# A change to a kernel

A Trainium2 kernel in Tile for eight cores. Each change is traced through the code before it is run; then its result is given, and at the end why.

## The inputs

From the reference program:

~~~python
kernel_name = 'mk_sandwich_d1_jaxref_r8_5de0bf'
~~~

The reference program's inputs, by name, type and shape, before any split over the cores:

~~~text
L0_attn_x: bfloat16 [4, 1024, 128]
L0_attn_ln_g: bfloat16 [128]
L0_attn_ln_b: bfloat16 [128]
L0_attn_wq: bfloat16 [128, 1024]
L0_attn_bq: bfloat16 [1024]
L0_attn_wk: bfloat16 [128, 1024]
L0_attn_bk: bfloat16 [1024]
L0_attn_wv: bfloat16 [128, 1024]
L0_attn_bv: bfloat16 [1024]
L0_attn_w0: bfloat16 [1024, 128]
L0_attn_b0: bfloat16 [128]
L0_ffn_router_w: bfloat16 [8, 128]
L0_ffn_lora_down: bfloat16 [8, 16, 128]
L0_ffn_lora_up: bfloat16 [8, 128, 16]
~~~

## The kernel

This version passes the check below. Lines that stand in the diff are not repeated here, as marked.

~~~python
import concourse.bass as bass
import concourse.tile as tile
from concourse import mybir
from concourse.dve_ops import TENSOR_TENSOR_REDUCE_ADD_MIN
from concourse.kernels.custom_comms.operand import get_peer_info
from concourse.libnrt import PhysicalAddress
from concourse.replica_groups import logical_to_physical_core_id
BF = mybir.dt.bfloat16
F32 = mybir.dt.float32
U32 = mybir.dt.uint32
ALU = mybir.AluOpType
ACT = mybir.ActivationFunctionType
X = mybir.AxisListType.X
ET = mybir.EngineType
GROUPS = [list(range(8))]
# ... lines 16 to 22 stand in the diff
        "L0_attn_wq": (None, "hbm"),
        "L0_attn_wk": (None, "hbm"),
        "L0_attn_wv": (None, "hbm"),
        "L0_attn_bq": ("hbm",),
        "L0_attn_bk": ("hbm",),
    }
def _peer(arm, rank):
    phys = logical_to_physical_core_id(arm.logical - arm.logical % 8 + rank, arm.node_id_4)
    info = get_peer_info(arm.pa, PhysicalAddress.from_phys(phys, node_id=arm.node_id_4))
    return info.peer_pid, info.peer_routing_id, info.peer_dma_mask
def _engines_between(arm, src, dst):
    base = arm.logical - arm.logical % 8
# ... lines 35 to 45 stand in the diff
    es = contextlib.ExitStack()
    with es:
        cp = es.enter_context(tc.sbuf_pool(name="const", bufs=1))
        wp = es.enter_context(tc.sbuf_pool(name="work", bufs=2))
        jp = es.enter_context(tc.sbuf_pool(name="junkp", bufs=4))
        ptp = es.enter_context(tc.sbuf_pool(name="pt", bufs=6))
        ps_s = es.enter_context(tc.psum_pool(name="ps_s", bufs=4))
# ... lines 53 to 59 stand in the diff
        weffr = cp.tile([128, 2, 128], BF, name="weffr")
        x_sb = cp.tile([128, NB, 128], BF, name="x_sb")
        xv = x_d[0].rearrange("(t p) e -> p t e", p=128)
        wq = cp.tile([128, 512], BF, name="wq")
        wk = cp.tile([128, 512], BF, name="wk")
        wv = cp.tile([128, 512], BF, name="wv")
        small = cp.tile([128, 18], BF, name="small")
        w0 = cp.tile([128, 8, 128], BF, name="w0")
        b0b = cp.tile([128, 128], BF, name="b0b")
        x_own = cp.tile([128, 4, 128], BF, name="x_own")
        rw = cp.tile([8, 128], BF, name="rw")
# ... lines 71 to 85 stand in the diff
        emask = cp.tile([128, 8], F32, name="emask")
        epst = cp.tile([128, 2], F32, name="epst")
        kb = cp.tile([128, 4, 1024], BF, name="kb")
        qT = cp.tile([128, 4, 1024], BF, name="qT")
        kT = cp.tile([128, 4, 1024], BF, name="kT")
        qa = cp.tile([128, 4, 1024], BF, name="qa")
        ka = cp.tile([128, 4, 1024], BF, name="ka")
        va = cp.tile([128, NB, 8, 65], BF, name="va")
        smallf = cp.tile([128, 10], F32, name="smallf")
        ONES = 0x3F803F80
        nc.vector.memset(ident[:], 0.0)
        nc.vector.memset(epst[:, 0:1], EPS)
        nc.vector.memset(epst[:, 1:2], EPS * EPS)
        mhalf = cp.tile([128, 4], F32, name="mhalf")
        nc.vector.memset(mhalf[:], -0.5)
        nc.vector.memset(mask[:], 0.0)
        nc.vector.memset(maskT[:], 0.0)
        nc.gpsimd.affine_select(out=ident[:], in_=ident[:], compare_op=ALU.not_equal, fill=1.0,
                                base=0, pattern=[[-1, 128]], channel_multiplier=1)
        nc.gpsimd.affine_select(out=mask[:, 0:128], in_=mask[:, 0:128], compare_op=ALU.is_ge, fill=-1e30,
                                base=0, pattern=[[1, 128]], channel_multiplier=-1)
# ... lines 107 to 114 stand in the diff
        nc.gpsimd.memset(emask[:], 1.0)
        nc.gpsimd.affine_select(out=emask[:], in_=emask[:], compare_op=ALU.is_ge, fill=0.0,
                                base=0, pattern=[[-16, 8]], channel_multiplier=1)
        nc.gpsimd.affine_select(out=emask[:], in_=emask[:], compare_op=ALU.is_ge, fill=0.0,
                                base=15, pattern=[[16, 8]], channel_multiplier=-1)
        mv = cp.tile([128, NB, 2], F32, name="mv")
        lnv = cp.tile([128, NB], F32, name="lnv")
        rs = cp.tile([128, NB], F32, name="rs")
        zn = cp.tile([128, NB, 128], BF, name="zn")
        xnT = cp.tile([128, NB * 128], BF, name="xnT")
        xhb = cp.tile([128, 4, 128], F32, name="xhb")
        mvo = cp.tile([128, 4, 2], F32, name="mvo")
        own = cp.tile([128, 4, 128], F32, name="own")
        w0o = cp.tile([128, 4, 128], BF, name="w0o")
        weff = cp.tile([128, 128], BF, name="weff")
        rwT = cp.tile([128, 8], BF, name="rwT")
        luT = cp.tile([128, 128], BF, name="luT")
        coll = es.enter_context(tc.collective(replica_groups=GROUPS, sems=9,
                                              shared_outs=[r[:] for r in rcv] + [g[:] for g in gb] + [weffr[:]]))
        es.enter_context(tc.manual_schedule(engines={ET.PE, ET.Activation, ET.DVE}))
        def ln_stats(hh):
            ts = range(hh * 4, hh * 4 + 4)
            sts = []
            for t in ts:
                st = wp.tile([128, 6], F32, name="st", bufs=4)
                nc.vector.bn_stats(out=st[:], in_=x_sb[:, t])
                sts.append(st)
            for t, st in zip(ts, sts):
                nc.vector.bn_aggr(out=mv[:, t], in_=st[:])
            tsl = slice(hh * 4, hh * 4 + 4)
            nc.scalar.activation(out=lnv[:, tsl], in_=mv[:, tsl, 1], func=ACT.Ln, bias=epst[:, 1:2], scale=1.0 + EPS)
            nc.scalar.activation(out=rs[:, tsl], in_=lnv[:, tsl], func=ACT.Exp, scale=-0.5)
        def ln_apply(hh):
            pT = ps_m.tile([128, 4, 128], BF, name="pT", tag="m")
            for t in range(hh * 4, hh * 4 + 4):
                nc.vector.tensor_scalar(out=zn[:, t], in0=x_sb[:, t], scalar1=mv[:, t, 0:1], scalar2=rs[:, t:t + 1],
                                        op0=ALU.subtract, op1=ALU.mult)
# ... lines 152 to 259 stand in the diff
            hov = ho[i][:, g * 256:(g + 1) * 256].rearrange("p (h d) -> p h d", h=4)
            rz = wp.tile([128, 4], F32, name="rz")
            if i == ORDER[-1]:
# ... lines 263 to 360 stand in the diff
                    n = sum(_engines_between(arm, s, 0) for s in range(1, 8))
                    coll.wait_inc(coll.sems[4 + t], n, acquire=[gb[t][:, 1:8]])
                else:
                    p = _peer(arm, 0)
                    coll.remote_dma(gb[t][:, r], gb[t][:, 0], remote_sem=coll.sems[4 + t], pid=p[0], routing_id=p[1],
                                    dma_engine_mask=p[2])
            state.setdefault("stored", []).append(t)
        def store(t):
            ov = out_d[:, :, :].rearrange("b (t h p) e -> t h p b e", h=2, p=128)[t]
            for arm in tc.SwitchCoreId([ET.SP], n=128):
                if arm.logical % 8 == 0:
                    for h in range(2):
                        nc.sync.dma_start(out=ov[h], in_=gb[t][:].rearrange("p (b h) e -> h p b e", h=2)[h])
        def prep_late():
# ... lines 375 to 394 stand in the diff
            bias = cp.tile([128, 128], F32, name="bias")
            nc.vector.tensor_tensor(out=bias[:], in0=pb[:], in1=b0b[:], op=ALU.add)
            for s in (3, 0, 1, 2):
# ... lines 398 to 404 stand in the diff
            nc.vector.tensor_copy(out=rwT[:], in_=prw[:, 0:8])
            nc.vector.tensor_copy(out=luT[:], in_=prw[:, 8:136])
# ... lines 407 to 413 stand in the diff
            nc.vector.tensor_copy(out=lg[:], in_=plg[:])
            top = cp.tile([128, 8], F32, name="top")
            nc.vector.max(out=top[:], in_=lg[:])
            neg = cp.tile([128, 1], F32, name="neg")
# ... lines 418 to 440 stand in the diff
            nc.gpsimd.tensor_copy(out=weffr[:, 0], in_=weffs[:])
            for arm in tc.SwitchCoreId([ET.Pool], n=128):
                p = _peer(arm, (arm.logical % 8) ^ 1)
# ... lines 444 to 505 stand in the diff
~~~

## The check

Each version is built for the chip and then run in the instruction-level simulator with its race detector on. The run must end, and the outputs must be finite and agree with the reference within bounds. A version can fail by a data race, a semaphore race, a deadlock, NaN or inf, wrong values, a read of memory that it has not written, or a refusal by the build. The simulator fills memory that was never written with NaN and refuses most reads of bytes that still belong to an earlier tile. Tile gives a tile its slot at its first write; tiles of one tag take their slots in the order in which the code first writes them, while other ready work may be reordered; a deadlock over slots is found when the kernel is built. The race detector takes semaphore waits and drains, with what follows from them, as order. Queue order serves between TensorE's matmuls and transposes, except in the row-tile case below; on another engine it does not order a compute instruction's write after an earlier compute instruction's read, whatever the distance. It also counts as data races, when nothing orders them, two engines on one PSUM bank and 32-partition quadrant, reads included; two matmuls from different row tiles of one tiling mode into one bank and quadrant; and two Pool instructions in which different Q7 cores both read or both write the same 16 partitions, the cores being counted from each operand's start partition. A wait on an engine's compute instruction covers its earlier compute instructions. Most reads of SBUF or PSUM bytes last written under another tensor's name are refused, padding included.

## Change 1, to the kernel above

~~~diff
--- before.py
+++ after.py
@@ -16,7 +16,6 @@
 EPS = 1e-5
 NB = 8
 ORDER = (7, 6, 0, 1, 2, 3, 4, 5)
-LEAD = 0.85
 def input_shard_spec():
     return {
         "L0_attn_x": (("core_a", "core_b"), None, None),
@@ -35,11 +34,22 @@
     a, b = (PhysicalAddress.from_phys(logical_to_physical_core_id(base + r, arm.node_id_4), node_id=arm.node_id_4)
             for r in (src, dst))
     return bin(get_peer_info(a, b).peer_dma_mask).count("1")
+class Clock:
+    def __init__(self):
+        self.pe = self.dve = self.act = self.pool = 0.0
+        self.s = [0.0] * 4
+        self.si = 0
+        self.tp = [0.0] * 2
+        self.ti = 0
+        self.o = 0.0
+    def on(self, eng, ns, after=0.0):
+        t = max(getattr(self, eng), self.pe, after) + ns
+        setattr(self, eng, t)
+        return t
 def kernel(tc, ins, outs):
     nc = tc.nc
     x_d, out_d = ins["L0_attn_x"], outs[0]
-    pid = nc.partition_id()
-    half = nc.snap(pid % 2)
+    half_v = nc.vector.snap(nc.vector.partition_id() % 2)
     def col(d):
         return d[:].rearrange("(c p) -> p c", p=128)
     import contextlib
@@ -53,7 +63,7 @@
         ps_t = es.enter_context(tc.psum_pool(name="ps_t", bufs=2))
         ps_o = es.enter_context(tc.psum_pool(name="ps_o", bufs=1))
         ps_m = es.enter_context(tc.psum_pool(name="ps_m", bufs=1))
-        snd = [cp.tile([128, 128], BF, name=f"snd{t}") for t in range(4)]
+        snd = [cp.tile([128, 2, 128], BF, name=f"snd{t}") for t in range(4)]
         rcv = [cp.tile([128, 128], BF, name=f"rcv{t}") for t in range(4)]
         gb = [cp.tile([128, 8, 128], BF, name=f"gb{t}") for t in range(4)]
         weffs = cp.tile([128, 128], BF, name="weffs")
@@ -71,15 +81,15 @@
         ld = cp.tile([128, 128], BF, name="ld")
         lu = cp.tile([128, 8, 16], BF, name="lu")
         nc.sync.dma_start(out=x_sb[:, 4:8], in_=xv[:, 4:8])
-        nc.scalar.dma_start(out=small[:, 0:1], in_=col(ins["L0_attn_ln_g"]))
-        nc.scalar.dma_start(out=small[:, 1:2], in_=col(ins["L0_attn_ln_b"]))
-        nc.scalar.dma_start(out=x_sb[:, 0:4], in_=xv[:, 0:4])
+        nc.gpsimd.dma_start(out=small[:, 0:1], in_=col(ins["L0_attn_ln_g"]))
+        nc.gpsimd.dma_start(out=small[:, 1:2], in_=col(ins["L0_attn_ln_b"]))
+        nc.gpsimd.dma_start(out=small[:, 2:6], in_=col(ins["L0_attn_bq"]))
+        nc.gpsimd.dma_start(out=small[:, 6:10], in_=col(ins["L0_attn_bk"]))
+        nc.scalar.preload_act_table_set("natural_log_exp_and_others")
         nc.sync.dma_start(out=wq[:], in_=ins["L0_attn_wq"][:, :])
         nc.sync.dma_start(out=wk[:], in_=ins["L0_attn_wk"][:, :])
-        nc.scalar.dma_start(out=small[:, 2:6], in_=col(ins["L0_attn_bq"]))
-        nc.scalar.dma_start(out=small[:, 6:10], in_=col(ins["L0_attn_bk"]))
+        nc.sync.dma_start(out=x_sb[:, 0:4], in_=xv[:, 0:4])
         nc.sync.dma_start(out=wv[:], in_=ins["L0_attn_wv"][:, :])
-        nc.scalar.preload_act_table_set("natural_log_exp_and_others")
         ident = cp.tile([128, 128], BF, name="ident")
         mask = cp.tile([128, 1024], BF, name="mask")
         maskT = cp.tile([128, 128], BF, name="maskT")
@@ -107,8 +117,8 @@
         nc.gpsimd.affine_select(out=maskT[:], in_=maskT[:], compare_op=ALU.is_ge, fill=-1e30,
                                 base=0, pattern=[[-1, 128]], channel_multiplier=1)
         nc.gpsimd.tensor_copy(out=smallf[:, 0:2], in_=small[:, 0:2])
+        nc.gpsimd.tensor_copy(out=smallf[:, 2:10], in_=small[:, 2:10])
         nc.gpsimd.memset(kb[0:64].rearrange("p c n -> p (c n)").bitcast(U32), 0)
-        nc.gpsimd.tensor_copy(out=smallf[:, 2:10], in_=small[:, 2:10])
         nc.gpsimd.memset(kb[0:1].rearrange("p c n -> p (c n)").bitcast(U32), ONES)
         nc.gpsimd.memset(ka[64:65].rearrange("p c n -> p (c n)").bitcast(U32), ONES)
         nc.gpsimd.memset(va[:, :, :, 64:65], 1.0)
@@ -152,108 +162,115 @@
                 nc.tensor.transpose(pT[:, t - hh * 4], zn[:, t], ident[:])
             nc.scalar.activation(out=xnT[:, hh * 512:(hh + 1) * 512], in_=pT[:].rearrange("p t e -> p (t e)"),
                                  func=ACT.Identity, scale=smallf[:, 0:1], bias=smallf[:, 1:2])
-        def evac(on_act, out, in_, bias):
-            if on_act:
+        m = Clock()
+        done = set()
+        def less_busy():
+            return "act" if m.act <= m.dve + 100 else "dve"
+        def evac(eng, out, in_, bias):
+            if eng == "act":
                 nc.scalar.activation(out=out, in_=in_, func=ACT.Identity, bias=bias)
             else:
                 nc.vector.tensor_scalar(out=out, in0=in_, scalar1=bias, scalar2=None, op0=ALU.add)
-        def proj_qk(c, n, q_act, k_act):
+        def proj_qk(c, n):
             sl = slice(n * 512, (n + 1) * 512)
-            p = ps_s.tile([128, 512], F32, name="pq", tag="s")
-            nc.tensor.matmul(p[:], lhsT=wq[:, c * 128:(c + 1) * 128], rhs=xnT[:, sl], start=True, stop=True)
-            evac(q_act, qT[:, c, sl], p[:], smallf[:, 2 + c:3 + c])
-            p2 = ps_s.tile([128, 512], F32, name="pk", tag="s")
-            nc.tensor.matmul(p2[:], lhsT=wk[:, c * 128:(c + 1) * 128], rhs=xnT[:, sl], start=True, stop=True)
-            evac(k_act, kT[:, c, sl], p2[:], smallf[:, 6 + c:7 + c])
-            nc.sync.dma_start(out=qa[0:64, c, sl], in_=qT[0:64, c, sl])
-            nc.sync.dma_start(out=ka[0:64, c, sl], in_=kT[0:64, c, sl])
-            nc.sync.dma_start(out=kb[64:128, c, sl], in_=kT[64:128, c, sl])
+            for w, dst, b in ((wq, qT, 2), (wk, kT, 6)):
+                p = ps_s.tile([128, 512], F32, name="pqk", tag="s")
+                nc.tensor.matmul(p[:], lhsT=w[:, c * 128:(c + 1) * 128], rhs=xnT[:, sl], start=True, stop=True)
+                m.pe = max(m.pe, m.s[m.si]) + 266
+                eng = less_busy()
+                evac(eng, dst[:, c, sl], p[:], smallf[:, b + c:b + 1 + c])
+                m.s[m.si] = m.on(eng, 571 if eng == "act" else 658)
+                m.si = (m.si + 1) % 4
+            if c % 2:
+                cs = slice(c - 1, c + 1)
+                nc.sync.dma_start(out=ka[0:64, cs, sl], in_=kT[0:64, cs, sl])
+                nc.sync.dma_start(out=kb[64:128, cs, sl], in_=kT[64:128, cs, sl])
+                nc.sync.dma_start(out=qa[0:64, cs, sl], in_=qT[0:64, cs, sl])
+                for i in range(n * 4, n * 4 + 4):
+                    ready[i, c // 2] = max(m.act, m.dve) + 3500
+            done.add(("qk", c, n))
         def proj_v(j):
             p = ps_t.tile([128, 512], F32, name="pv", tag="tp")
             nc.tensor.matmul(p[:], lhsT=xnT[:, j * 128:(j + 1) * 128], rhs=wv[:], start=True, stop=True)
-            nc.scalar.copy(out=va[:, j, :, 0:64], in_=p[:].rearrange("p (h d) -> p h d", h=8))
+            m.pe = max(m.pe, m.tp[m.ti]) + 266
+            eng = less_busy()
+            (nc.scalar.copy if eng == "act" else nc.vector.tensor_copy)(
+                out=va[:, j, :, 0:64], in_=p[:].rearrange("p (h d) -> p h d", h=8))
+            m.tp[m.ti] = m.on(eng, 478 if eng == "act" else 598)
+            m.ti = 1 - m.ti
+            done.add(("v", j))
         nmb = {}
         nm1 = {}
+        ready = {}
         def visit(i, tiles):
             sps = []
-            for (c, hh, s, n) in tiles:
+            m.pe += 110
+            for k, (c, hh, s, n) in enumerate(tiles):
                 rows = slice(hh * 64, hh * 64 + 64)
                 sp = ps_s.tile([128, 512], F32, name="sp", tag="s")
                 nc.tensor.matmul(sp[:, 0:n], lhsT=qT[rows, c, i * 128:(i + 1) * 128],
                                  rhs=kT[rows, c, i * 128 + s:i * 128 + s + n], start=True, stop=True)
                 sps.append(sp)
+                if k % 2 == 0:
+                    m.pe = max(m.pe, m.s[m.si], m.s[(m.si + 1) % 4]) + n * 0.513 + 4
+                m.s[m.si] = m.on("dve", n * 1.04 + 73)
+                m.si = (m.si + 1) % 4
+            m.pe += 110
             w = (NB - i) * 128
             if i not in nmb:
-                nmb[i] = wp.tile([128, 8], BF, name="nmb")
+                nmb[i] = wp.tile([128, 8], BF, name="nmb", bufs=3)
                 nm1[i] = wp.tile([128, 8], F32, name="nm1") if w > 512 else None
             for sp, (c, hh, s, n) in zip(sps, tiles):
-                h = hh * 4 + c
+                h = c // 2 * 4 + hh * 2 + c % 2
                 last = s + n == w
                 junk = jp.tile([128, 512], BF, name="junk")
                 nc.vector.custom_op(TENSOR_TENSOR_REDUCE_ADD_MIN, out=junk[:, 0:n], in0=sp[:, 0:n],
                                     in1=mask[:, s:s + n], s0=3e38 if s == 0 else nm1[i][:, h:h + 1], s1=-1.0,
                                     accum_out=(nmb if last else nm1)[i][:, h:h + 1])
-        def finish_max(i):
+        def finish_max(i, hf):
             isl = slice(i * 128, (i + 1) * 128)
-            pm = ps_m.tile([8, 128], BF, name="pm", tag="m")
-            nc.tensor.transpose(pm[:], nmb[i][:], ident[:])
-            nmr = wp.tile([8, 128], BF, name="nmr")
+            cs = slice(hf * 2, hf * 2 + 2)
+            pm = ps_m.tile([4, 128], BF, name="pm", tag="m")
+            nc.tensor.transpose(pm[:], nmb[i][:, hf * 4:hf * 4 + 4], ident[:])
+            m.pe += 70
+            nmr = wp.tile([4, 128], BF, name="nmr")
             nc.vector.tensor_copy(out=nmr[:], in_=pm[:])
-            nc.sync.dma_start(out=qa[64:65, :, isl], in_=nmr[0:4])
-            nc.sync.dma_start(out=qT[0:1, :, isl], in_=nmr[4:8])
-        def a_visits(i):
-            w = (NB - i) * 128
-            if w > 512:
-                return [[(c, hh, s, min(512, w - s)) for s in range(0, w, 512) for hh in range(2)] for c in range(4)]
-            return [[(cc, hh, 0, w) for cc in (c, c + 1) for hh in range(2)] for c in (0, 2)]
-        a_steps = []
-        fin_at = {}
-        for i in ORDER:
-            for v in a_visits(i):
-                a_steps.append((sum(n for (_, _, _, n) in v) + 75 * len(v), lambda i=i, v=v: visit(i, v)))
-            fin_at[i] = len(a_steps)
-        a_state = {"n": 0, "done": 0, "pend": []}
-        def run_a():
-            k = a_state["n"]
-            a_steps[k][1]()
-            for i in a_state["pend"]:
-                finish_max(i)
-            a_state["pend"] = [i for i in ORDER if fin_at[i] == k + 1]
-            a_state["n"] += 1
-            a_state["done"] += a_steps[k][0]
-            if a_state["n"] == len(a_steps):
-                flush_max()
-        def flush_max():
-            for i in a_state["pend"]:
-                finish_max(i)
-            a_state["pend"] = []
+            m.on("dve", 131)
+            nc.sync.dma_start(out=qa[64:65, cs, isl], in_=nmr[0:2])
+            nc.sync.dma_start(out=qT[0:1, cs, isl], in_=nmr[2:4])
+            ready[i, hf] = max(ready[i, hf], m.dve + 2800)
         hT = {}
         ho = {}
         state = {"o": None}
         def st_exp(i, blocks):
             isl = slice(i * 128, (i + 1) * 128)
             tp = ps_t.tile([128, 4, 128], F32, name="tp", tag="tp")
+            m.pe = max(m.pe, m.tp[m.ti])
             for k, (c, hh, j) in enumerate(blocks):
                 kk, qq, K = (ka, qa, 65) if hh == 0 else (kb, qT, 128)
                 if j == i:
                     nc.tensor.matmul(tp[:, k], lhsT=ident[:], rhs=maskT[:], start=True, stop=False)
+                    m.pe += 69
                 nc.tensor.matmul(tp[:, k], lhsT=kk[0:K, c, j * 128:(j + 1) * 128], rhs=qq[0:K, c, isl],
                                  start=j != i, stop=True)
+                m.pe += 69
             pt = ptp.tile([128, 4, 128], BF, name="pt")
             nc.scalar.activation(out=pt[:], in_=tp[:], func=ACT.Exp, scale=0.125)
-            return pt
+            m.tp[m.ti] = m.on("act", 478, m.pe + 100)
+            m.ti = 1 - m.ti
+            return pt, m.act + 100
         def av(i, blocks, pt):
             for k, (c, hh, j) in enumerate(blocks):
                 h = c * 2 + hh
                 hx = h % 4
                 if hx == 0 and j == i:
                     state["o"] = ps_o.tile([128, 4, 65], F32, name="op")
+                    m.pe = max(m.pe, m.o)
                 op = state["o"]
                 nc.tensor.matmul(op[:, hx], lhsT=pt[:, k], rhs=va[:, j, h], start=j == i, stop=j == NB - 1)
+                m.pe += 36
                 if hx == 3 and j == NB - 1:
                     norm(i, h // 4, op)
-                    if h == 7:
-                        start_tail(i)
         def norm(i, g, op):
             if g == 0:
                 ho[i] = wp.tile([128, 512], BF, name="ho")
@@ -263,98 +280,111 @@
                 nc.vector.reciprocal(out=rz[:], in_=op[:, :, 64])
                 nc.vector.tensor_tensor(out=hov, in0=op[:, :, 0:64], in1=rz[:].unsqueeze(2).to_broadcast([128, 4, 64]),
                                         op=ALU.mult)
-                return
-            oe = wp.tile([128, 4, 65], F32, name="oe")
-            nc.scalar.copy(out=oe[:], in_=op[:])
-            nc.vector.reciprocal(out=rz[:], in_=oe[:, :, 64])
-            nc.gpsimd.tensor_tensor(out=hov, in0=oe[:, :, 0:64], in1=rz[:].unsqueeze(2).to_broadcast([128, 4, 64]),
-                                    op=ALU.mult)
+                m.o = t = m.on("dve", 530, m.pe + 100)
+            else:
+                oe = wp.tile([128, 4, 65], F32, name="oe")
+                nc.scalar.copy(out=oe[:], in_=op[:])
+                m.o = m.on("act", 268, m.pe + 100)
+                nc.vector.reciprocal(out=rz[:], in_=oe[:, :, 64])
+                nc.gpsimd.tensor_tensor(out=hov, in0=oe[:, :, 0:64], in1=rz[:].unsqueeze(2).to_broadcast([128, 4, 64]),
+                                        op=ALU.mult)
+                m.on("dve", 94, m.act)
+                t = m.on("pool", 570, m.dve + 100)
+            if g == 1:
+                gens.append([tail(i), t + 100])
         gens = []
-        now = {"n": 0}
-        def start_tail(i):
-            gens.append([tail(i), now["n"] + 3])
-        def advance(force=False):
-            for g in list(gens):
-                if force or g[1] <= now["n"]:
-                    try:
-                        d = next(g[0])
-                        g[1] = now["n"] + (d or 2)
-                    except StopIteration:
-                        gens.remove(g)
+        def step(g):
+            try:
+                g[1] = next(g[0])
+            except StopIteration:
+                gens.remove(g)
         def tail(i):
             t = i // 2
-            if t not in hT:
+            first = t not in hT
+            if first:
                 hT[t] = wp.tile([128, 2, 4, 128], BF, name="hT")
-                first = True
-            else:
-                first = False
             ph = ps_m.tile([128, 4, 128], BF, name="ph", tag="m")
             for c in range(4):
                 nc.tensor.transpose(ph[:, c], ho[i][:, c * 128:(c + 1) * 128], ident[:])
+            m.pe += 4 * 69
             nc.vector.tensor_copy(out=hT[t][:, i % 2], in_=ph[:])
+            m.on("dve", 330)
             if first:
                 return
-            yield
+            yield m.dve + 100
             po = ps_m.tile([128, 2, 128], F32, name="po", tag="m")
             for bb in range(2):
                 for c in range(4):
                     nc.tensor.matmul(po[:, bb], lhsT=hT[t][:, bb, c], rhs=w0o[:, c], start=c == 0, stop=c == 3)
-            nc.scalar.copy(out=snd[t][:], in_=po[:, bass.ds(1 - half, 1)].rearrange("p o e -> p (o e)"))
-            nc.vector.tensor_tensor(out=own[:, t], in0=po[:, bass.ds(half, 1)].rearrange("p o e -> p (o e)"),
+            m.pe += 8 * 69
+            nc.scalar.copy(out=snd[t][:], in_=po[:])
+            nc.vector.tensor_tensor(out=own[:, t], in0=po[:, bass.ds(half_v, 1)].rearrange("p o e -> p (o e)"),
                                     in1=xhb[:, t], op=ALU.add)
+            m.on("dve", 200)
+            m.on("act", 270)
             for arm in tc.SwitchCoreId([ET.Pool], n=128):
-                p = _peer(arm, (arm.logical % 8) ^ 1)
-                coll.remote_dma(rcv[t][:], snd[t][:], remote_sem=coll.sems[t], pid=p[0], routing_id=p[1],
+                r = arm.logical % 8
+                p = _peer(arm, r ^ 1)
+                coll.remote_dma(rcv[t][:], snd[t][:, 1 - r % 2], remote_sem=coll.sems[t], pid=p[0], routing_id=p[1],
                                 dma_engine_mask=p[2])
             coll.wait_inc(coll.sems[t], 16, acquire=[rcv[t][:]])
-            yield 6
+            m.on("pool", 500, m.act)
+            yield m.act + 3000
             yield from post(t)
         def rsqrt(out, var):
             nc.gpsimd.tensor_scalar(out=out, in0=var, scalar1=EPS, scalar2=None, op0=ALU.add)
             nc.gpsimd.tensor_tensor(out=out, in0=out, in1=mhalf[:, 0:out.shape[1]], op=ALU.pow)
         def stats(in_, name):
             st = wp.tile([128, 6], F32, name=name + "st")
-            m = wp.tile([128, 2], F32, name=name + "mv")
+            mm = wp.tile([128, 2], F32, name=name + "mv")
             r = wp.tile([128, 1], F32, name=name + "r")
             nc.vector.bn_stats(out=st[:], in_=in_)
-            nc.vector.bn_aggr(out=m[:], in_=st[:])
-            rsqrt(r[:], m[:, 1:2])
-            return m, r
+            nc.vector.bn_aggr(out=mm[:], in_=st[:])
+            rsqrt(r[:], mm[:, 1:2])
+            m.on("dve", 410)
+            m.on("pool", 600, m.dve)
+            return mm, r
         def post(t):
-            e = nc.vector if t == ORDER[-1] // 2 else nc.gpsimd
+            fast = t == ORDER[-1] // 2
+            e, en = (nc.vector, "dve") if fast else (nc.gpsimd, "pool")
+            c_tt, c_ts = (202, 256) if fast else (381, 763)
             y = wp.tile([128, 128], F32, name="y", bufs=4)
             e.tensor_tensor(out=y[:], in0=own[:, t], in1=rcv[t][:], op=ALU.add)
-            yield
-            m, r = stats(y[:], "pa")
-            yield
+            yield m.on(en, c_tt) + 100
+            mm, r = stats(y[:], "pa")
+            yield m.pool + 100
             x1 = wp.tile([128, 128], F32, name="x1", bufs=4)
-            e.tensor_scalar(out=x1[:], in0=y[:], scalar1=m[:, 0:1], scalar2=r[:], op0=ALU.subtract, op1=ALU.mult)
+            e.tensor_scalar(out=x1[:], in0=y[:], scalar1=mm[:, 0:1], scalar2=r[:], op0=ALU.subtract, op1=ALU.mult)
             e.tensor_tensor(out=x1[:], in0=x1[:], in1=x_own[:, t], op=ALU.add)
-            yield 3
-            m, r = stats(x1[:], "pb")
-            yield
+            yield m.on(en, c_tt + c_ts + 100) + 100
+            mm, r = stats(x1[:], "pb")
+            yield m.pool + 100
             z = wp.tile([128, 128], BF, name="z", bufs=4)
-            e.tensor_scalar(out=z[:], in0=x1[:], scalar1=m[:, 0:1], scalar2=r[:], op0=ALU.subtract, op1=ALU.mult)
-            yield 3
+            e.tensor_scalar(out=z[:], in0=x1[:], scalar1=mm[:, 0:1], scalar2=r[:], op0=ALU.subtract, op1=ALU.mult)
+            yield m.on(en, c_ts) + 100
             pz = ps_m.tile([128, 128], BF, name="pz", tag="m")
             nc.tensor.transpose(pz[:], z[:], ident[:])
+            m.pe += 70
             zT = wp.tile([128, 128], BF, name="zT", bufs=4)
             nc.vector.tensor_copy(out=zT[:], in_=pz[:])
-            yield
+            yield m.on("dve", 131, m.pe + 100) + 100
             if t == 0:
                 yield from gates(zT)
             while not state.get("weff"):
-                yield
+                yield m.pe + 1000
             pf = ps_m.tile([128, 128], F32, name="pf", tag="m")
             nc.tensor.matmul(pf[:], lhsT=zT[:], rhs=weff[:], start=True, stop=False)
             nc.tensor.matmul(pf[:], lhsT=zT[:], rhs=ident[:], start=False, stop=True)
+            m.pe += 140
             f = wp.tile([128, 128], F32, name="f", bufs=4)
             nc.vector.tensor_copy(out=f[:], in_=pf[:])
-            m, r = stats(f[:], "pf")
-            yield 3
+            m.on("dve", 300, m.pe + 100)
+            mm, r = stats(f[:], "pf")
+            yield m.pool + 100
             f2 = wp.tile([128, 128], F32, name="f2")
-            e.tensor_scalar(out=f2[:], in0=f[:], scalar1=m[:, 0:1], scalar2=r[:], op0=ALU.subtract, op1=ALU.mult)
+            e.tensor_scalar(out=f2[:], in0=f[:], scalar1=mm[:, 0:1], scalar2=r[:], op0=ALU.subtract, op1=ALU.mult)
             e.tensor_tensor(out=gb[t][:, 0], in0=f2[:], in1=x1[:], op=ALU.add)
+            m.on(en, c_tt + c_ts + 100)
             for arm in tc.SwitchCoreId([ET.Pool], n=128):
                 r = arm.logical % 8
                 if r == 0:
@@ -375,20 +405,23 @@
             nc.sync.dma_start(out=w0[:], in_=ins["L0_attn_w0"][:, :].rearrange("(c p) e -> p c e", p=128))
             nc.sync.dma_start(out=small[:, 10:18], in_=col(ins["L0_attn_bv"]))
             nc.sync.dma_start(out=b0b[:], in_=ins["L0_attn_b0"][:].partition_broadcast(128))
-            nc.sync.dma_start(out=x_own[:], in_=x_d[0].rearrange("(t h p) e -> h p t e", h=2, p=128)[bass.ds(half, 1)]
+            half_s = nc.sync.snap(nc.sync.partition_id() % 2)
+            nc.sync.dma_start(out=x_own[:], in_=x_d[0].rearrange("(t h p) e -> h p t e", h=2, p=128)[bass.ds(half_s, 1)]
                               .rearrange("o p t e -> (o p) t e"))
             nc.sync.dma_start(out=rw[:], in_=ins["L0_ffn_router_w"][:, :])
             nc.sync.dma_start(out=ld[:], in_=ins["L0_ffn_lora_down"][:, :, :].rearrange("e r h -> (e r) h"))
             nc.sync.dma_start(out=lu[:], in_=ins["L0_ffn_lora_up"][:, :, :].rearrange("e h r -> h e r"))
-            yield
+            yield m.pe + 7000
             bvb = cp.tile([128, 8, 128], BF, name="bvb")
             ro = cp.tile([128, 4], F32, name="ro")
-            nc.vector.tensor_copy(out=mvo[:], in_=mv[:].rearrange("p (t h) s -> p t h s", h=2)[:, :, bass.ds(half, 1)]
+            nc.vector.tensor_copy(out=mvo[:], in_=mv[:].rearrange("p (t h) s -> p t h s", h=2)[:, :, bass.ds(half_v, 1)]
                                   .rearrange("p t o s -> p t (o s)"))
             rsqrt(ro[:], mvo[:, :, 1])
             nc.gpsimd.tensor_copy(out=bvb[:], in_=small[:, 10:18].unsqueeze(2).to_broadcast([128, 8, 128]))
-            nc.vector.tensor_copy(out=w0o[:], in_=w0[:, bass.ds(half * 4, 4)])
-            yield 4
+            nc.vector.tensor_copy(out=w0o[:], in_=w0[:, bass.ds(half_v * 4, 4)])
+            m.on("pool", 2000)
+            m.on("dve", 300)
+            yield m.pool + 200
             pb = ps_m.tile([128, 128], F32, name="pb", tag="m")
             for c in range(8):
                 nc.tensor.matmul(pb[:], lhsT=bvb[:, c], rhs=w0[:, c], start=c == 0, stop=c == 7)
@@ -398,7 +431,8 @@
                 nc.gpsimd.tensor_scalar(out=xhb[:, s], in0=x_own[:, s], scalar1=mvo[:, s, 0:1], scalar2=ro[:, s:s + 1],
                                         op0=ALU.subtract, op1=ALU.mult)
                 nc.gpsimd.tensor_tensor(out=xhb[:, s], in0=xhb[:, s], in1=bias[:], op=ALU.add)
-            yield
+            m.on("pool", 4800, m.dve)
+            yield m.pe + 300
             prw = ps_m.tile([128, 136], BF, name="prw", tag="m")
             nc.tensor.transpose(prw[:, 0:8], rw[:], ident[0:8, 0:8])
             nc.tensor.transpose(prw[:, 8:136], lu[:].rearrange("p e r -> p (e r)"), ident[:])
@@ -407,7 +441,7 @@
         def gates(zT0):
             z0b = cp.tile([128, 128], BF, name="z0b")
             nc.gpsimd.tensor_copy(out=z0b[:], in_=zT0[:, 0:1].to_broadcast([128, 128]))
-            yield
+            yield m.on("pool", 200) + 100
             plg = ps_m.tile([128, 8], F32, name="plg", tag="m")
             nc.tensor.matmul(plg[:], lhsT=z0b[:], rhs=rwT[:], start=True, stop=True)
             lg = cp.tile([128, 8], F32, name="lg")
@@ -418,23 +452,24 @@
             nc.gpsimd.tensor_scalar(out=neg[:], in0=top[:, 0:1], scalar1=-1.0, scalar2=None, op0=ALU.mult)
             sel = cp.tile([128, 8], F32, name="sel")
             nc.gpsimd.tensor_scalar(out=sel[:], in0=lg[:], scalar1=top[:, 1:2], scalar2=None, op0=ALU.is_ge)
-            yield
+            m.on("dve", 350, m.pe + 100)
+            yield m.on("pool", 300, m.dve) + 100
             ex = cp.tile([128, 8], F32, name="ex")
             nc.scalar.activation(out=ex[:], in_=lg[:], func=ACT.Exp, bias=neg[:])
-            yield
+            yield m.on("act", 193) + 100
             nc.gpsimd.tensor_tensor(out=ex[:], in0=ex[:], in1=sel[:], op=ALU.mult)
             em = cp.tile([128, 8], F32, name="em")
             nc.gpsimd.tensor_tensor(out=em[:], in0=ex[:], in1=emask[:], op=ALU.mult)
-            yield
+            yield m.on("pool", 400) + 100
             zs = cp.tile([128, 3], F32, name="zs")
             nc.vector.tensor_reduce(out=zs[:, 0:1], in_=ex[:], axis=X, op=ALU.add)
             nc.vector.tensor_reduce(out=zs[:, 1:2], in_=em[:], axis=X, op=ALU.add)
             nc.vector.reciprocal(out=zs[:, 2:3], in_=zs[:, 0:1])
-            yield
+            yield m.on("dve", 400) + 100
             ldg = cp.tile([128, 128], BF, name="ldg")
             nc.gpsimd.tensor_scalar(out=ldg[:], in0=ld[:], scalar1=zs[:, 1:2], scalar2=zs[:, 2:3], op0=ALU.mult,
                                     op1=ALU.mult)
-            yield 3
+            yield m.on("pool", 763) + 100
             pw = ps_m.tile([128, 128], F32, name="pw", tag="m")
             nc.tensor.matmul(pw[:], lhsT=ldg[:], rhs=luT[:], start=True, stop=True)
             nc.vector.tensor_copy(out=weffs[:], in_=pw[:])
@@ -444,62 +479,96 @@
                 coll.remote_dma(weffr[:, 1], weffs[:], remote_sem=coll.sems[8], pid=p[0], routing_id=p[1],
                                 dma_engine_mask=p[2])
             coll.wait_inc(coll.sems[8], 16, acquire=[weffr[:, 1]])
-            yield 6
-            nc.gpsimd.tensor_copy(out=weff[:], in_=weffr[:, bass.ds(half, 1)].rearrange("p o e -> p (o e)"))
+            yield m.on("pool", 700, m.dve) + 3000
+            nc.vector.tensor_copy(out=weff[:], in_=weffr[:, bass.ds(half_v, 1)].rearrange("p o e -> p (o e)"))
             state["weff"] = True
-            yield
+            yield m.on("dve", 200) + 100
+        def a_visits(i):
+            w = (NB - i) * 128
+            if w > 512:
+                return [[(c, hh, s, min(512, w - s)) for s in range(0, w, 512) for hh in range(2)] for c in range(4)]
+            return [[(cc, hh, 0, w) for cc in (c, c + 1) for hh in range(2)] for c in (0, 2)]
+        a_q = [(i, v) for i in ORDER for v in a_visits(i)]
+        b_q = []
+        for i in ORDER:
+            blocks = [(c, hh, j) for c in range(4) for hh in range(2) for j in range(i, NB)]
+            b_q += [(i, blocks[k:k + 4]) for k in range(0, len(blocks), 4)]
+        c_q = [("qk", 0, 0), ("qk", 1, 0), ("v", 7), ("v", 6), ("qk", 2, 0), ("qk", 3, 0)] + [("v", j) for j in range(5, -1, -1)]
+        fin = []
+        av_q = []
+        def a_start():
+            i, v = a_q[0]
+            n = 0 if i < 4 else 1
+            if any(("qk", c, k) not in done for (c, _, _, _) in v for k in {n, 1}):
+                return None
+            return max(m.pe, m.s[m.si], m.s[(m.si + 1) % 4])
+        def b_start():
+            i, blocks = b_q[0]
+            hf = max(c for (c, _, _) in blocks) // 2
+            if (i, hf) not in fin_done or len(av_q) >= 4:
+                return None
+            return max(m.pe, m.tp[m.ti], ready[i, hf])
+        fin_done = set()
         ln_stats(1)
         ln_stats(0)
         ln_apply(1)
-        proj_qk(0, 1, True, False)
+        m.act = m.pe = m.dve = m.pool = 8000.0
+        proj_qk(0, 1)
         ln_apply(0)
+        m.dve += 1000
         for c in range(1, 4):
-            proj_qk(c, 1, True, c % 2 == 1)
-        for j in (7, 6):
-            proj_v(j)
-        run_a()
-        run_a()
-        proj_qk(0, 0, True, True)
-        run_a()
-        proj_qk(1, 0, True, True)
-        run_a()
-        proj_v(5)
-        proj_qk(2, 0, True, True)
-        run_a()
-        proj_qk(3, 0, True, True)
+            proj_qk(c, 1)
         late = prep_late()
-        gens.append([late, 1])
-        next(late)
-        vs = [4, 3, 2, 1, 0]
-        b_steps = []
-        for i in ORDER:
-            blocks = [(c, hh, j) for c in range(4) for hh in range(2) for j in range(i, NB)]
-            for k in range(0, len(blocks), 4):
-                b_steps.append((i, blocks[k:k + 4]))
-        first = {i: min(k for k, b in enumerate(b_steps) if b[0] == i) for i in ORDER}
-        total_a = sum(s[0] for s in a_steps)
-        base = a_state["done"]
-        pend = []
-        for n, (i, blocks) in enumerate(b_steps):
-            now["n"] = n
-            while a_state["n"] < len(a_steps) and (
-                    a_state["done"] - base < (total_a - base) * n / (LEAD * len(b_steps)) or a_state["n"] <= fin_at[i]):
-                if vs and i == 0 or len(vs) > 5 - n:
-                    proj_v(vs.pop(0)) if vs else None
-                run_a()
-            while vs and i == 0:
-                proj_v(vs.pop(0))
-            pend.append((i, blocks, st_exp(i, blocks)))
-            if len(pend) > 2:
-                av(*pend.pop(0))
-            advance()
-            while a_state["n"] == len(a_steps) and state.get("stored"):
+        gens.append([late, next(late)])
+        while a_q or b_q or c_q or av_q or fin:
+            for f in list(fin):
+                if f[0] <= m.pe:
+                    fin.remove(f)
+                    finish_max(f[1], f[2])
+                    fin_done.add((f[1], f[2]))
+            for g in list(gens):
+                if g[1] <= m.pe:
+                    step(g)
+            while not a_q and state.get("stored"):
                 store(state["stored"].pop(0))
-        for p in pend:
-            now["n"] += 1
-            av(*p)
-            advance()
+            cand = []
+            if a_q and (t := a_start()) is not None:
+                cand.append((t, m.dve - m.pe - 200, "a"))
+            if b_q and (t := b_start()) is not None:
+                cand.append((t, m.act - m.pe, "b"))
+            if av_q and all(("v", j) in done for (_, _, j) in av_q[0][2]):
+                cand.append((max(m.pe, av_q[0][0]), -1e9, "v"))
+            if c_q:
+                cand.append((max(m.pe, m.s[m.si], min(m.act, m.dve)), m.act - m.pe, "c"))
+            if not cand:
+                nxt = [f[0] for f in fin]
+                m.pe = max(m.pe, min(nxt))
+                continue
+            t, _, k = min(cand, key=lambda q: (max(q[0], m.pe + 30), q[1]))
+            if fin and min(f[0] for f in fin) < t:
+                m.pe = max(m.pe, min(f[0] for f in fin))
+                continue
+            if k == "a":
+                i, v = a_q.pop(0)
+                visit(i, v)
+                c, _, s, n = v[-1]
+                if c % 2 and s + n == (NB - i) * 128:
+                    fin.append((m.dve + 100, i, c // 2))
+            elif k == "b":
+                i, blocks = b_q.pop(0)
+                m.pe = max(m.pe, t)
+                pt, at = st_exp(i, blocks)
+                av_q.append((at, i, blocks, pt))
+            elif k == "v":
+                at, i, blocks, pt = av_q.pop(0)
+                m.pe = max(m.pe, at)
+                av(i, blocks, pt)
+            else:
+                it = c_q.pop(0)
+                (proj_qk if it[0] == "qk" else proj_v)(*it[1:])
         while gens:
-            advance(force=True)
+            g = min(gens, key=lambda g: g[1])
+            m.pe = max(m.pe, g[1])
+            step(g)
             while state.get("stored"):
                 store(state["stored"].pop(0))
~~~

### Trace

1. Hunks in order.
- `LEAD` goes. `Clock` arrives, a host-side timing model.
- `half` becomes `half_v` (DVE) and `half_s` (SP).
- `snd` grows to [128,2,128].
- Bias and gain loads move to the Pool queue, and `x_sb[:, 0:4]` moves to SP. The table preload moves up, and `smallf[:, 2:10]` is copied before the `kb` memset.
- `proj_qk`/`proj_v` pick ACT or DVE by model and copy two c at once.
- `visit` uses a new column index h and `nmb` with bufs=3.
- `finish_max` works by halves, with `pm` and `nmr` at [4,128].
- `tail`, `post`, `gates` and `prep_late` yield times. `weff` is copied by DVE.
- The driver becomes a greedy loop over `a_q`, `b_q`, `c_q`, `av_q`, `fin` and `gens`.

2. Registers. `half_v` is used in `own`, `mvo`, `w0o` and `weff`, all `nc.vector`. `half_s` is used only by `nc.sync.dma_start(out=x_own...)`. The old ACT use (`snd`) is now a static copy and the old Pool use (`weff`) is on DVE. No engine uses another's register.

3. Exchange. `nc.scalar.copy(out=snd[t][:], in_=po[:])` writes both halves, 256 columns each side. Core r sends `snd[t][:, 1 - r % 2]`. For r=0 that is half 1, which peer 1 owns; for r=1 it is half 0. The shape [128,128] matches `rcv[t]`. The wait is still 16 on `sems[t]`, one send each. ACT and DVE both read the `po` bank, but these are Tile-tracked accesses of one tensor, which Tile serializes per bank.

4. `weff` on DVE reads `weffr`: slot 0 comes from the Pool copy, slot 1 from the remote write under `acquire=[weffr[:, 1]]`. The fast `post` already reads `rcv` on DVE after the same kind of acquire. Both producers precede it in the code.

5. Max columns. h = c//2*4 + hh*2 + c%2. For hf=1, columns 4,5 are hh=0, c=2,3 and columns 6,7 are hh=1. After the transpose, `nmr[0:2]` goes to `qa[64:65, 2:4]` and `nmr[2:4]` to `qT[0:1, 2:4]`. This is the right mapping. The transpose reads only four columns, all written: `fin` is appended when c is odd and s+n equals w, after both c of the half.

6. Does overwriting `qT` row 0 come before the `qa` copy or a score that needs it? `a_start` demands ("qk",c,n) and ("qk",c,1). The odd c has emitted `nc.sync.dma_start(out=qa[0:64, cs, sl]...)`, and all visits of the half stand before `finish_max`. Tile then orders the write after these reads. `ready[i, hf]` exists by then too.

7. Is `w0o` or `xhb` read by `tail(6)` before `prep_late` has emitted its writes? This depends on the model, so it is run.
- All clocks start at 8000. `proj_qk(0,1)`: pe 8532, act 8837, dve 9190, then dve 10190.
- c=1: pe 9064, act 9979, ready half 0 = 13690.
- c=2: pe 9596, act 10550, dve 10848.
- c=3: pe 10245, act 11121, dve 11506, ready half 1 = 15006.
- `next(late)` gives 10245+7000 = 17245.

8. Loop, first trips.
- "a" has t=10848 and "c" has 11121, so visit(7, c 0/1) runs: dve 12330, pe 11686, fin 12430.
- "c" qk(0,0): pe 12244, act 12549, dve 12988.
- visit(7, c 2/3) at 12330: dve 13812, fin 13912, pe 13168.
- `finish_max(7,0)`: dve 13943, ready 16743.
- qk(1,0): dve 14601. visit(6, c 0/1): dve 15957.
- `finish_max(7,1)`: dve 16088, ready[7,1] = 18888.

9. Row 7's second b step therefore sets pe to at least 18888, past 17245, so late step 2 (`w0o`) is emitted on the next trip, with pool at about 20900 and step 3 due near 21100. `norm(6,1)` comes later and queues on `m.pool`, so `tail(6)` is due at least 570+100 past that pool value, after step 3. `late` also stands first in `gens`, and `po` needs a second step of `tail(6)`. `w0o` and `xhb` come first.

10. Slot deadlock on `ho` (2 slots)? The write of `ho` in `norm(i+2,0)` waits for the slot that the transposes of `tail(i)` free.
- `tail(7)` is due near 26700. `norm(0,0)` follows row 6 and eight exps of 478, beyond 28000.
- `tail(6)` may be pushed by the 4800 to about 27800. `norm(1,0)` is beyond 32000.
- For the last rows, row 3 to row 5 half: 8 and 3 exps give about 5.2 us, against a pool backlog of single ops under about 2 us. That holds.

11. Other slots.
- `nmb`, bufs=3: a visit's start waits for model slots of the previous one, so `fin` lags one or two visits and at most two rows are live.
- `pt` 6: `len(av_q) >= 4` closes it.
- `ps_m` with one slot: every tile is read before the next yield.
- `ps_s`: at most four `sp` per visit. `op`: FIFO `av_q`, with `norm` before the next h%4==0.
- Banks: 4+2+1+1 = 8.

12. `stats` tiles (2 slots) live over a yield. After `weff`, t=3 and t=0 reach `pf` together near 52 us, t=1 later. Were three to overlap, the reader `e` is Pool, which is not manually ordered and could still run. t=2, with DVE as reader, comes last.

13. Loop exits. With `c_q` nonempty there is always a candidate. Once it is empty all v are done, so `a_q` and `av_q` offer candidates, and a blocked `b_q` with neither implies a pending `fin`. So `min(nxt)` is not taken over nothing. `while not state.get("weff")` adds 1000 each time and lets t=0 advance.

14. `st_exp` reads: `ka`/`kb` for j up to 7 need both n, which `a_start` required for i<4; i≥4 needs n=1 only. `va` is guarded by ("v", j). `ka[64:65]` and `kb[0:1]` ones stay in the setup. The new Pool DMAs into `small` have no cast the old queues could not also have refused.

15. Weighing: the riskiest new thing is program order set by a model, with `w0o`/`xhb` before `po` and `ho` slots. The first is closed by ready[7,1]=18888 against 17245 and by queueing on `m.pool`, the second by row lengths. Whether `nc.vector.partition_id()` is accepted is not printed. No fault was found, and a pass is forecast.

Verdict before the run: it passes the check (chance of passing: 80 in 100).

### Result

The version passed the check.

## Why change 1 passed

A near version read memory that it had not written, or went out of bounds:

~~~text
concourse.bass_interp.WorkerFailure: Worker process crashed during simulation: 1 (exit code 1), 2 (exit code 1), 3 (exit code 1), 4 (exit code 1), 5 (exit code 1), 6 (exit code 1), 7 (exit code 1), 8 (exit code 1)
Worker 1 raised RuntimeError: Attempt to read data for psum tensor pm_336 (id: 21) accessed memory that's potentially conflicting with
- pT_253 (line 158, id: 4)
(The other workers' errors are in this exception's `raised`, and on stderr.)
~~~

From that version to this one:

~~~diff
--- before.py
+++ after.py
@@ -221,7 +221,6 @@
                 nmb[i] = wp.tile([128, 8], BF, name="nmb", bufs=3)
                 nm1[i] = wp.tile([128, 8], F32, name="nm1") if w > 512 else None
-                nc.gpsimd.memset(nmb[i][:], 0.0)
             for sp, (c, hh, s, n) in zip(sps, tiles):
-                h = hh * 4 + c
+                h = c // 2 * 4 + hh * 2 + c % 2
                 last = s + n == w
                 junk = jp.tile([128, 512], BF, name="junk")
@@ -232,13 +231,12 @@
             isl = slice(i * 128, (i + 1) * 128)
             cs = slice(hf * 2, hf * 2 + 2)
-            pm = ps_m.tile([128, 128], BF, name="pm", tag="m")
-            for hh in range(2):
-                nc.tensor.transpose(pm[hh * 64:hh * 64 + 2, :], nmb[i][:, hh * 4 + hf * 2:hh * 4 + hf * 2 + 2], ident[:])
-            m.pe += 140
-            nmr = wp.tile([128, 128], BF, name="nmr")
+            pm = ps_m.tile([4, 128], BF, name="pm", tag="m")
+            nc.tensor.transpose(pm[:], nmb[i][:, hf * 4:hf * 4 + 4], ident[:])
+            m.pe += 70
+            nmr = wp.tile([4, 128], BF, name="nmr")
             nc.vector.tensor_copy(out=nmr[:], in_=pm[:])
             m.on("dve", 131)
             nc.sync.dma_start(out=qa[64:65, cs, isl], in_=nmr[0:2])
-            nc.sync.dma_start(out=qT[0:1, cs, isl], in_=nmr[64:66])
+            nc.sync.dma_start(out=qT[0:1, cs, isl], in_=nmr[2:4])
             ready[i, hf] = max(ready[i, hf], m.dve + 2800)
         hT = {}
~~~

The place where the near version broke is `finish_max`, where DVE reads the whole of a PSUM tile that shares a single slot with other tiles (`ps_m`, `bufs=1`, tag "m"). In this version `pm` is [4, 128]. One transpose of four `nmb` columns writes all four rows, so `nc.vector.tensor_copy(out=nmr[:], in_=pm[:])` reads nothing else.

The near version made `pm` [128, 128] but wrote only rows 0 to 1 and 64 to 65. The same copy read all 128 partitions, so 124 of them were never written as `pm`. The message names the remains: `pm_336` conflicts with `pT_253`, an earlier tile of tag "m". The rule that decides it is the checker's: most reads of bytes last written under another tensor's name are refused, and this `nc.vector.tensor_copy` is such a read.

The DMAs there took only `nmr[0:2]` and `nmr[64:66]`, which were written rows, so the stale rows reached no result through those lines. What a chip would do with the near version was not run.

The compact tile is also mapped correctly. The transpose of columns `hf * 4` to `hf * 4 + 3` puts hh=0 in rows 0 and 1 and hh=1 in rows 2 and 3. Those are the rows that the two DMAs send to `qa[64:65, cs, isl]` and `qT[0:1, cs, isl]`.

The trace in hindsight. The forecast was right. Step 5 came nearest: it checked the column mapping and that the four `nmb` columns are written. It never compared the rows of `pm` that are written with the rows that the copy reads, which is the point where the near version broke. The clock values of steps 7 and 8 recompute from the code, to within rounding. Step 9 is false in its detail, and step 15 repeats it: the loop reaches 17245 at row 7's first b step, not its second. That step starts at 16743, and its eight matmuls of 69 bring `m.pe` to 17295. Late step 2 is therefore emitted on the trip after it, with the Pool clock at about 19300 and step 3 due near 19500. Both come earlier than the trace says, so its conclusion that `w0o` and `xhb` come first stands. Steps 10, 11 and 12 rest partly on estimated model times for the later rows, not on a full run of the loop. The pass settles the doubt of step 15 about `nc.vector.partition_id()`, and those of slot deadlock and of `w0o`/`xhb` order, for this version.

To carry over. When a change reshapes a PSUM tile in a shared slot or splits its writes, compare the partitions written with those that each whole-tile read covers, since rows in between may still hold an earlier tile's bytes.
